# A change to a kernel

A Trainium2 kernel in raw Bass. Each change is traced through the code before it is run; then its result is given, and at the end why.

## The reference

~~~python
import numpy as np
import jax
import jax.numpy as jnp
def _softmax(x, axis=-1):
    return jax.nn.softmax(x, axis=axis)
def _gelu(x):
    return jax.nn.gelu(x, approximate=True)
def _silu(x):
    return jax.nn.silu(x)
def _sigmoid(x):
    return jax.nn.sigmoid(x)
def _layernorm(x, axis=-1, eps=1e-05):
    m = jnp.mean(x, axis=axis, keepdims=True)
    v = jnp.var(x, axis=axis, keepdims=True)
    return (x - m) / jnp.sqrt(v + eps)
def _scatter_add(tgt, idx, src, axis=0):
    return tgt.at[idx].add(src)
def _segment_sum(src, seg, n):
    return jax.ops.segment_sum(src, seg, n)
kernel_name = 'mk_adj_resnorm_d1_adj_r2_fc2b85'
def setup_inputs(seed: int=0):
    np.random.seed(seed)
    _w = jnp.asarray
    def _rec_inputs():
        import jax
        import jax.numpy as jnp
        _gk = jax.random.key(seed)
        x = -0.000929 + 1 * jax.random.normal(jax.random.fold_in(_gk, 1), (8192, 128), jnp.float32)
        _a = jax.random.bernoulli(jax.random.fold_in(_gk, 2), 0.000488281, (8192, 8192))
        _a = jnp.logical_or(_a, jnp.eye(8192, dtype=bool))
        _af = _a.astype(jnp.float32)
        _af = _af * jax.random.uniform(jax.random.fold_in(_gk, 3), (8192, 8192), jnp.float32, 0.05, 1)
        adj = _af
        return (x, adj)
    x, adj = _rec_inputs()
    def _L0_gnn_setup():
        import jax, jax.numpy as jnp
        import numpy as np
        N, D = (4096, 128)
        key = jax.random.key(seed)
        k1, k2 = jax.random.split(key)
        h = jax.random.normal(k1, (N, D), dtype=jnp.float32)
        adj = jax.random.uniform(k2, (N, N), dtype=jnp.float32)
        I = jnp.eye(N, dtype=jnp.float32)
        lambda_ = jnp.array(1.0, dtype=jnp.float32)
        return {'h': h, 'adj': adj, 'I': I, 'lambda_': lambda_}
    _L0_gnn_all = _L0_gnn_setup()
    _L0_gnn_in = {k: v for k, v in _L0_gnn_all.items() if k in ('lambda_',)}
    del _L0_gnn_all
    return {'x': x, 'adj': adj, 'L0_gnn_lambda_': _L0_gnn_in['lambda_']}
def reference(x, adj, L0_gnn_lambda_):
    import jax
    import jax.numpy as jnp
    def _L0_gnn_ref(h, adj, I, lambda_):
        import jax, jax.numpy as jnp
        import numpy as np
        N, D = (4096, 128)
        lambda_max = 1.0 + jax.nn.relu(lambda_)
        alpha = (2.0 * lambda_max - 2.0) / lambda_max
        beta = 2.0 / lambda_max
        Ak = alpha * I + beta * adj
        row_sum = Ak.sum(axis=1)
        d_inv_sqrt = jnp.power(row_sum, -0.5)
        d_inv_sqrt = jnp.where(jnp.isinf(d_inv_sqrt), 0.0, d_inv_sqrt)
        A = d_inv_sqrt[:, None] * Ak * d_inv_sqrt[None, :]
        return A @ h
    eye = jnp.eye(8192, dtype=adj.dtype)
    x = _layernorm(x + _L0_gnn_ref(x, adj, eye, L0_gnn_lambda_), axis=-1)
    return x
_drawn_inputs = setup_inputs
def setup_inputs(seed=0):
    import zlib
    import numpy as np
    out = dict(_drawn_inputs(seed))
    spreads = {}
    factors = {}
    for name, (base, spread) in spreads.items():
        noise = np.random.default_rng([zlib.crc32(name.encode()), seed]).standard_normal(out[name].shape)
        drawn = base * np.exp(spread * noise) if base else spread * noise
        out[name] = jnp.asarray(drawn.astype(out[name].dtype))
    for name, factor in factors.items():
        out[name] = (out[name] * factor).astype(out[name].dtype)
    return out
~~~

## The kernel

This version passes the check below. Parts that the changes do not touch are left out, as marked.

~~~python
from contextlib import ExitStack
import concourse.bass as bass
from concourse import mybir
ALU = mybir.AluOpType
ACT = mybir.ActivationFunctionType
AXIS = mybir.AxisListType
F32 = mybir.dt.float32
F32R = mybir.dt.float32r
P = 128
K = 4
W = P * K
D = 128
HALF = 2 * W
EPS = 1e-5
SLOTS = 19
BAND = 3
HELD_MAX = 11
HELD_EARLY = 14
EARLY_TO = 6
LEAD = 4
BANKS = 3
LAG = 2
HI_BUFS = 4
SPLIT_FROM = 3
RESIDENT = 5
TURN_LAG = 2
STATS_LAG = 4
NORM_LAG = 9
LOAD_US = 2.49
X_US = 0.62
PLAIN_US = 1.73
SPLIT_US = 1.41
HI_US = 1.06
LO_US = 1.2
GATHER_US = 0.65
FLAT_US = 2.1
SUM_US = 2.4
MARGIN_US = 0.3
FIRST_FINAL = (5, 6)
DEFERRED = ("scale", "ready", "parts")
FINAL_CHAIN = {0: "scale", 1: "ready", 2: "parts"}
SCALES_AT = 4
FLAT_FROM = 11
WIDE_FROM = 11
WIDE_SLOTS = 2
LATE_Y = (13, 14)
def due_step(r, c, np_):
    if c == np_ - 5:
        return np_ - 4 + r % 2
    if c == np_ - 4 and r < 4:
        return np_ - 2
    return c if c < np_ - 4 else np_ - 1
class Block:
    def __init__(self, r, c, flat=False):
        self.r, self.c, self.flat = r, c, flat
        self.sum_no = self.flat_no = self.piece = None
        self.opens = False
        self.m = None
        self.halves = []
        self.slot = self.round = None
        self.after_sum = self.after_flat = self.after_product = None
class Item:
    def __init__(self, r, blocks):
        self.r, self.blocks = r, blocks
        self.g = self.before = self.bank = self.resident = None
class RowSum:
    def __init__(self, r):
        self.r, self.g, self.bank = r, None, None
def y_before(c):
    if c in LATE_Y:
        return None
    return c - 2 if c - 2 not in LATE_Y else c - 4
class Step:
    def __init__(self, t, np_, kept, places):
        self.t = t
        row = t + 1
        self.ups = [Block(row, c, (row, c) not in places) for c in range(np_ - 1, t, -1)] if row < np_ else []
        self.flats = [b for b in self.ups if b.flat]
        for j, b in enumerate(self.flats):
            b.piece = j
        self.sums = [b for b in self.ups if not b.flat]
        if self.sums:
            self.sums[0].opens = True
        self.ups = self.flats + self.sums
        held, below, again = [], [], []
        for r in range(row if t >= 0 else 0):
            due = [c for c in range(r, t + 1) if (c if (r, c) in kept else due_step(r, c, np_)) == t]
            if due:
                item = Item(r, [kept.get((r, c)) or Block(r, c) for c in due])
                (held if due == [t] and (r, t) in kept else again).append(item)
        if t >= 0:
            below = [Item(r, [Block(r, t)]) for r in range(row, np_)]
        if row == np_:
            again.sort(key=lambda x: (x.r not in FIRST_FINAL, x.r < np_ - RESIDENT, x.r))
        self.held, self.below, self.again = held, below, again
        self.items = held + below + again
        self.order = self.arrange()
    def arrange(self):
        ups = [("sum", b) for b in self.ups]
        held = [("mul", x) for x in self.held]
        rest = [("mul", x) for x in self.below + self.again]
        order = []
        if self.below and ups:
            order += [ups.pop(0), rest.pop(0)]
        lead = min(LEAD - 1, len(ups))
        while lead or held:
            if lead:
                order.append(ups.pop(0))
                lead -= 1
            if held:
                order.append(held.pop(0))
        while ups:
            if rest:
                order.append(rest.pop(0))
            order.append(ups.pop(0))
        order += rest
        if not self.ups:
            return order
        row = self.t + 1
        at = max(i for i, e in enumerate(order) if e[0] == "sum") + 1
        if self.below:
            at = max(at, 4)
        out, todo = order[:at] + [("fold", row)], ["rows", "scale", "ready", "parts"]
        for e in order[at:]:
            out.append(e)
            if e[0] == "mul" and todo:
                out.append((todo.pop(0), row))
        return out + [(k, row) for k in todo]
class Plan:
    def __init__(self, np_):
        self.np_ = np_
        kept = {}
        places = self.choose(np_)
        self.steps = []
        for t in range(-1, np_):
            st = Step(t, np_, kept, places)
            self.steps.append(st)
            for b in st.sums:
                kept[(b.r, b.c)] = b
        self.number()
        self.place()
        self.split()
    def choose(self, np_):
        held = set()
        load = [0] * (np_ + 1)
        for d in range(np_):
            for r in range(min(np_ - d, FLAT_FROM)):
                span = range(r, r + d + 1)
                if d < BAND or all(load[s] < (HELD_EARLY if s <= EARLY_TO else HELD_MAX) for s in span):
                    held.add((r, r + d))
                    for s in span:
                        load[s] += 1
        return held
    def number(self):
        self.products, self.sums, self.flats, self.loads = [], [], [], []
        self.at, self.release = {}, {}
        self.last_lower, self.row_user = {}, {}
        self.gathers = []
        pos = 0
        for st in self.steps:
            for kind, e in st.order:
                pos += 1
                if kind == "sum":
                    if e.flat:
                        e.flat_no = len(self.flats)
                        self.flats.append(e)
                    else:
                        e.sum_no = len(self.sums)
                        self.sums.append(e)
                    self.loads.append(e)
                    self.at[e] = self.release[e] = pos
                elif kind == "rows":
                    x = self.row_user[e] = RowSum(e)
                    x.g = len(self.gathers)
                    self.gathers.append(x)
                    x.bank = x.g % BANKS
                elif kind == "mul":
                    if e.r >= self.np_ - RESIDENT:
                        e.resident = e.r - (self.np_ - RESIDENT)
                    else:
                        e.g = len(self.gathers)
                        e.before = next((v.g for v in reversed(self.gathers)
                                         if isinstance(v, Item) and v.r == e.r), None)
                        self.gathers.append(e)
                        e.bank = e.g % BANKS
                    for b in e.blocks:
                        b.m = len(self.products)
                        self.products.append(b)
                        if b not in self.at:
                            self.loads.append(b)
                            self.at[b] = pos
                        self.release[b] = pos
                        if b.c == b.r - 1:
                            self.last_lower[b.r] = e
        final = self.steps[-1]
        rotating = [x for x in final.items if x.g is not None]
        self.first_final = rotating[0].g
        self.turn_bank = (self.first_final + 2) % BANKS
        for i, x in enumerate(rotating):
            x.bank = (self.first_final + i % 2) % BANKS
    def split(self):
        self.halves, self.split_end, self.plain_end = [], {}, {}
        self.wide_half = None
        last_t = self.steps[-1].t
        dma, act, dve, pe = 5.0, 0.0, 0.0, 0.0
        ended, finished, landed, y_at, parts_at, scaled_at = {}, {}, {}, {}, {}, {}
        half_end, taken = [], [0.0] * len(self.gathers)
        seen = [0]
        self.estimate = {}
        def land(b):
            nonlocal dma
            dma = max(dma, ended.get(b.prev, 0.0) + 0.3) + LOAD_US
            landed[b] = dma + 1.0
        def gather_to(count):
            nonlocal dve
            while seen[0] < count:
                x = self.gathers[seen[0]]
                dve = max(dve, finished[x]) + GATHER_US
                taken[seen[0]] = dve
                seen[0] += 1
        def chain(kind, r):
            nonlocal dve, pe
            if kind == "fold":
                dve = max(dve, flat_end) + 1.2
                if r >= 1:
                    x = self.last_lower[r]
                    if x.g is not None:
                        gather_to(x.g + 1)
                    dve = max(dve, finished[x]) + 0.65
                scaled_at[r] = dve
            elif kind == "rows":
                pe = max(pe, scaled_at[r] + 0.1) + 0.5
                finished[self.row_user[r]] = pe + 0.2
            elif kind == "scale":
                gather_to(self.row_user[r].g + 1)
                dve += 0.7
                self.estimate[r] = dve
                scaled_at[r] = dve + 1.3
            elif kind == "ready":
                dve = max(dve, scaled_at[r]) + 0.8
                y_at[r] = dve
            elif kind == "parts":
                dve += 1.0
                parts_at[r] = dve
        def choose(b, st, first):
            nonlocal act, dve, pe
            oldest = st.t if st.ups else st.t - 1
            begin = max(pe, landed[b])
            if first and first.g is not None and self.bank_free(first) > 0:
                begin = max(begin, taken[self.bank_free(first) - 1])
            best = None
            for n in ((2,) if b.c < oldest else (0, 1, 2) if b.c >= SPLIT_FROM else (0,)):
                a, v, p = act, dve, begin if n == 2 else max(begin, y_at[b.c])
                p += PLAIN_US * (2 - n)
                ends = []
                for i in range(n):
                    m = len(half_end) + i
                    bufs = HI_BUFS + (2 * WIDE_SLOTS if st.t >= WIDE_FROM else 0)
                    old = (half_end + ends)[m - bufs] if m >= bufs else 0.0
                    a = max(a, landed[b], old) + HI_US
                    v = max(v, a + 0.1) + LO_US
                    p = max(p, v + MARGIN_US, parts_at[b.c]) + SPLIT_US
                    ends.append(p)
                if best is None or p < best[0]:
                    best = p, a, v, n, ends
            pe, act, dve, n, ends = best
            half_end.extend(ends)
            ended[b] = pe
            if n and self.wide_half is None and st.t >= WIDE_FROM:
                self.wide_half = len(self.halves)
            for h in range(2 - n, 2):
                b.halves.append((h, len(self.halves)))
                self.halves.append(2 * b.m + h + 1)
            if n:
                self.split_end[b.c] = 2 * b.m + 2
            if n < 2:
                self.plain_end[b.c] = 2 * b.m + 2
        flat_end = 0.0
        for st in self.steps[:-1]:
# ... lines 280 to 299 left out
        final = self.steps[-1]
        items = [e for _, e in final.order]
        blocks = [(e, b) for e, x in enumerate(items) for b in x.blocks]
        ends = {e: q for q, (e, _) in enumerate(blocks)}
        for q, (e, b) in enumerate(blocks):
            if b not in landed:
                land(b)
            choose(b, final, items[e] if b is items[e].blocks[0] else None)
            if b is items[e].blocks[-1]:
                dma += X_US
            if q in FINAL_CHAIN:
                chain(FINAL_CHAIN[q], last_t)
# ... lines 312 to 314 left out
            for f, end in ends.items():
                if end == q:
                    finished[items[f]] = pe + 0.2
                if end + LAG == q and items[f].g is not None:
                    gather_to(items[f].g + 1)
                if end + TURN_LAG == q:
                    pe += 0.45
                if end + STATS_LAG == q:
                    dve += 2.25
                if end + NORM_LAG == q:
                    act += 1.65
        self.estimate["end"] = pe + 9
        last = {}
        self.hi_user = []
        for n in range(len(self.halves)):
            self.hi_user.append(last.get(self.hi_buf(n)))
            last[self.hi_buf(n)] = n
    def hi_buf(self, n):
        return n % HI_BUFS if n < self.wide_half else (n - self.wide_half) % (HI_BUFS + 2 * WIDE_SLOTS)
    def bank_free(self, x):
        return x.g - (BANKS - 1) if x.g < self.first_final + 2 else x.g - (BANKS - 2)
    def place(self):
        last = [None] * SLOTS
        rounds = [0] * SLOTS
        free = set(range(SLOTS))
        self.wide = self.y_late = None
        wide = {b for st in self.steps if st.t >= WIDE_FROM for x in st.items for b in x.blocks}
        self.epi, self.epi_before = [], []
        opening = {x.blocks[0]: e for e, (_, x) in enumerate(self.steps[-1].order) if e % K == 0}
        y_late = {b for st in self.steps if st.t + 1 >= LATE_Y[0] for x in st.items for b in x.blocks}
        def freed(s):
            return self.release[last[s]] if last[s] else 0
        for b in self.loads:
            if b in opening:
                s = min(free, key=freed)
                self.epi.append(s)
                self.epi_before.append(last[s])
                free -= {s}
            if self.wide is None and b in wide:
                self.wide = sorted(free, key=freed)[:WIDE_SLOTS]
                self.wide_before = [last[s] for s in self.wide]
                free -= set(self.wide)
            if self.y_late is None and b in y_late and b.sum_no is None:
                self.y_late = min(free, key=freed)
                self.y_late_before = last[self.y_late]
                free -= {self.y_late}
            s = min(free, key=freed)
            assert freed(s) < self.at[b]
            b.prev = last[s]
            if last[s]:
                if last[s].m is not None:
                    b.after_product = 2 * last[s].m + 2
                elif last[s].flat:
                    b.after_flat = last[s].flat_no + 1
                else:
                    b.after_sum = last[s].sum_no + 1
            rounds[s] += 1
            b.slot, b.round = s, rounds[s]
            last[s] = b
def flat_parts(j, n):
    run, parts = n * W, []
    lo, end = j * K * W, (j + 1) * K * W
    while lo < end:
        k = lo // run
        hi = min((k + 1) * run, end)
        parts.append((k, lo // (K * W) - k * run // (K * W), lo - j * K * W, hi - j * K * W))
        lo = hi
    return parts
def gnn_resnorm(nc, x, adj, flat, lam, out):
    N = x.shape[0]
    NP = N // W
    LAST = NP - 1
    plan = Plan(NP)
    flat_of = {st.t + 1: len(st.flats) for st in plan.steps}
    flat_from = {r: sum(flat_of[q] for q in range(r)) for r in flat_of}
    PARTS = max((p[1] + 1 for r, n in flat_of.items() for j in range(n) for p in flat_parts(j, n)), default=1)
    held_sums = {st.t + 1: len(st.sums) for st in plan.steps}
    sums_to = {st.t + 1: sum(len(v.sums) for v in plan.steps if v.t <= st.t) for st in plan.steps}
    final = plan.steps[-1]
    final_items = [e for _, e in final.order]
    final_blocks = [(e, b) for e, x in enumerate(final_items) for b in x.blocks]
    ends = {e: q for q, (e, _) in enumerate(final_blocks)}
    first_resident = NP - RESIDENT
    adj_rows = adj.rearrange("c r p f -> (c r p) f")
    x_rows = x.rearrange("(r p k) d -> (r p) (k d)", p=P, k=K)
    out_rows = out.rearrange("(r p k) d -> (r p) (k d)", p=P, k=K)
    with ExitStack() as ctx:
        def sb(name, shape, dtype=F32):
            return ctx.enter_context(nc.sbuf_tensor(name, shape, dtype))
        def ps(name, shape):
            return ctx.enter_context(nc.psum_tensor(name, shape, F32))
        def sem(name):
            return ctx.enter_context(nc.semaphore(name))
        acc = sb("acc", [P, first_resident * W])
        part = sb("part", [P, HALF])
        y = sb("y", [P, 2, W])
        y_hi = sb("y_hi", [P, 2, W], F32R)
        y_lo = sb("y_lo", [P, 2, W], F32R)
        hi = sb("hi", [P, HI_BUFS, HALF], F32R)
        neg_half = sb("neg_half", [P, K])
        neg_one = sb("neg_one", [P, K])
        ident = sb("ident", [P, P])
        lam_sb = sb("lam_sb", [P, 1])
        coef = sb("coef", [P, 8])
        alpha, beta = coef[:, 4:5], coef[:, 3:4]
        rs = sb("rs", [P, 5, K])
        flat_sum = sb("flat_sum", [P, 2, K, PARTS])
        flat_all = sb("flat_all", [P, K])
        row_all = sb("row_all", [P, K])
        base = sb("base", [P, K])
        d_all = sb("d_all", [P, NP * K])
        eps = sb("eps", [P, NP * K])
        nbr = sb("nbr", [P, NP * K])
        last_eps = sb("last_eps", [P, K])
        n = NP * K
        mv = part[:, :2 * n].rearrange("p (e k v) -> p e k v", k=K, v=2)
        rstd = part[:, 2 * n:3 * n].rearrange("p (e k) -> p e k", k=K)
        shift = part[:, 3 * n:4 * n].rearrange("p (e k) -> p e k", k=K)
        stats = part[:, 4 * n:4 * n + 12 * K].rearrange("p (b k v) -> p b k v", b=2, k=K)
        var_eps = sb("var_eps", [P, K])
        nmean = sb("nmean", [P, K])
        with ExitStack() as early:
            slots = [early.enter_context(nc.sbuf_tensor(f"slot{s}", [P, K * W], F32)) for s in range(SLOTS)]
        slots_r = [sb(f"slot_r{s}", [P, K * W], F32R) for s in range(SLOTS)]
        prod = ps("prod", [P, BANKS * 512])
        resident = ps("resident", [P, RESIDENT * 512])
        slot_loaded = [sem(f"slot_loaded{s}") for s in range(SLOTS)]
        x_loaded = [sem(f"x_loaded{p}") for p in range(2)]
        xe_loaded = [sem(f"xe_loaded{e}") for e in range(NP)]
        lam_loaded = sem("lam_loaded")
        pool_set = sem("pool_set")
        ident_set = sem("ident_set")
        dve_chain = sem("dve_chain")
        pool_chain = sem("pool_chain")
        summed = sem("summed")
        flat_summed = sem("flat_summed")
        flat_cleared = sem("flat_cleared")
        folded = sem("folded")
        row_summed = sem("row_summed")
# ... lines 454 to 458 left out
        hi_ready = sem("hi_ready")
        lo_ready = sem("lo_ready")
        multiplied = sem("multiplied")
        gathered = sem("gathered")
        scales_ready = sem("scales_ready")
        staged = sem("staged")
        transposed = sem("transposed")
        mixed = sem("mixed")
        stats_done = sem("stats_done")
        norm_ready = sem("norm_ready")
        last_asked = sem("last_asked")
        last_scale = sem("last_scale")
        normed = sem("normed")
        last_normed = sem("last_normed")
        stored = sem("stored")
        def adj_block(b):
            if b.flat:
                return flat[flat_from[b.r] + b.piece]
            return adj_rows[(b.c * NP + b.r) * P:(b.c * NP + b.r + 1) * P, :]
        def row_bank(r):
            j = plan.row_user[r].bank
            return prod[:, j * 512:(j + 1) * 512]
        def y_part(c, lo):
            if c in LATE_Y:
                j = 2 * LATE_Y.index(c) + lo
                return slots_r[plan.y_late][:, j * W:(j + 1) * W]
            return (y_lo if lo else y_hi)[:, c % 2, :]
        def bank(x):
            if x.resident is not None:
                return resident[:, x.resident * 512:(x.resident + 1) * 512]
            return prod[:, x.bank * 512:(x.bank + 1) * 512]
        def hi_part(n, dtype=F32R):
            j = plan.hi_buf(n)
            if j < HI_BUFS:
                return hi[:, j, :] if dtype == F32R else hi[:, j, :].bitcast(F32)
            s, cols = plan.wide[(j - HI_BUFS) // 2], slice(j % 2 * HALF, (j % 2 + 1) * HALF)
            return slots_r[s][:, cols] if dtype == F32R else slots_r[s][:, cols].bitcast(F32)
        def panel(r):
            if r < first_resident:
                return acc[:, r * W:(r + 1) * W]
            j = final_items[(r - first_resident) % 2].r
            return acc[:, j * W:(j + 1) * W]
        def turned(e):
            j = plan.turn_bank
            return resident[:, :512] if e >= 4 and e % 2 == 0 else prod[:, j * 512:(j + 1) * 512]
        def wait_load(eng, b):
            eng.wait_ge(slot_loaded[b.slot], 16 * b.round)
        def slot_free(eng, b):
            if b.m is not None:
                eng.wait_ge(multiplied, 2 * b.m + 2)
            elif b.flat:
                eng.wait_ge(flat_summed, b.flat_no + 1)
            else:
                eng.wait_ge(summed, b.sum_no + 1)
        def own_x(e):
            return slots[plan.epi[e // K]][:, e % K * W:(e % K + 1) * W]
        def by_k(ap):
            return ap.rearrange("p (k d) -> p k d", k=K)
        block = ctx.enter_context(nc.Block())
        @block.sync
        def _(sp):
            def load_x(r):
                if r >= 2:
                    sp.wait_ge(y_ready, r - 1)
                    sp.wait_ge(multiplied, plan.plain_end.get(r - 2, 0))
                if r - 2 >= SPLIT_FROM:
                    sp.wait_ge(y_parts, r - 2 - SPLIT_FROM + 1)
                sp.dma_start(y[:, r % 2, :], x_rows[r * P:(r + 1) * P, :]).then_inc(x_loaded[r % 2], 16)
            def load(b):
                if b.after_sum is not None:
                    sp.wait_ge(summed, b.after_sum)
                if b.after_flat is not None:
                    sp.wait_ge(flat_summed, b.after_flat)
                if b.after_product is not None:
                    sp.wait_ge(multiplied, b.after_product)
                sp.dma_start(slots[b.slot][:, :], adj_block(b)).then_inc(slot_loaded[b.slot], 16)
            def load_own(e, x):
                slot_free(sp, plan.epi_before[e // K])
                sp.dma_start(own_x(e), x_rows[x.r * P:(x.r + 1) * P, :]).then_inc(xe_loaded[e], 16)
            sp.dma_start(lam_sb[:, :], lam[0:1, 0:1].to_broadcast([P, 1])).then_inc(lam_loaded, 16)
            load_x(0)
            for st in plan.steps:
                for n, (kind, e) in enumerate(st.order):
                    if kind == "sum":
                        load(e)
                    elif kind == "mul":
                        for b in e.blocks:
                            if b.sum_no is None:
                                load(b)
                        if st is final:
                            load_own(n, e)
                    if n == 8 and 0 <= st.t < LAST:
                        load_x(st.t + 1)
            for e, x in enumerate(final_items):
                if e < LAST:
                    sp.wait_ge(normed, e + 1)
                else:
                    sp.wait_ge(last_normed, 1)
                sp.dma_start(out_rows[x.r * P:(x.r + 1) * P, :], own_x(e)).then_inc(stored, 16)
            sp.wait_ge(stored, NP * 16)
        @block.tensor
        def _(pe):
            def product(x, b):
                p = b.c % 2
                first, last = b is x.blocks[0], b is x.blocks[-1]
                begins = first and (x.resident is None or b.c == 0)
                if len(b.halves) < 2:
                    pe.wait_ge(y_ready, b.c + 1)
                if first and x.resident is None and plan.bank_free(x) > 0:
                    pe.wait_ge(gathered, plan.bank_free(x))
                wait_load(pe, b)
# ... lines 570 to 572 left out
                for k in plain:
# ... lines 574 to 577 left out
                    if k % 2:
                        mm.then_inc(multiplied, 1)
                for h, n in b.halves:
                    pe.wait_ge(y_parts, b.c - SPLIT_FROM + 1)
                    pe.wait_ge(lo_ready, n + 1)
                    for j in range(2):
# ... lines 584 to 591 left out
                        mm = pe.matmul(bank(x), y_part(b.c, 1)[:, cols], hi_k, start=False, stop=(last and done == K),
                                       skip_group_check=x.resident is not None)
                    mm.then_inc(multiplied, 1)
            def row_sums(r):
                pe.wait_ge(folded, r + 1)
                if r == 0:
                    pe.wait_ge(ident_set, 1)
                if plan.bank_free(plan.row_user[r]) > 0:
                    pe.wait_ge(gathered, plan.bank_free(plan.row_user[r]))
                n = P if held_sums[r] else 1
                for k in range(K):
                    mm = pe.transpose(row_bank(r)[:, k * P:k * P + n], part[:n, k:W:K], ident[:n, :n])
                mm.then_inc(row_summed, 1)
            def turn(e):
                x = final_items[e]
                if x.resident is None:
                    pe.wait_ge(gathered, x.g + 1)
                else:
                    pe.wait_ge(staged, sum(v.resident is not None for v in final_items[:e + 1]))
                if e == 0:
                    pe.wait_ge(gathered, plan.first_final)
# ... lines 613 to 637 left out
        def _(dve):
            link_count = [0]
            gather_count = [0]
            def link(ins):
                link_count[0] += 1
                ins.then_inc(dve_chain, 1)
                dve.wait_ge(dve_chain, link_count[0])
# ... lines 645 to 650 left out
            def block_sum(b):
                src = slots[b.slot][:, :]
                wait_load(dve, b)
                if b.opens:
                    if b.r >= 1:
                        dve.wait_ge(row_summed, b.r)
                    nc.vector.tensor_tensor(part[:, :], src[:, :HALF], src[:, HALF:], ALU.add).then_inc(summed, 1)
                else:
                    dve.wait_ge(summed, b.sum_no)
                    link(nc.vector.tensor_tensor(part[:, :], part[:, :], src[:, :HALF], ALU.add))
                    nc.vector.tensor_tensor(part[:, :], part[:, :], src[:, HALF:], ALU.add).then_inc(summed, 1)
            def split_lo(b):
                for h, n in b.halves:
                    cols = slice(h * HALF, (h + 1) * HALF)
                    dve.wait_ge(hi_ready, n + 1)
                    nc.vector.tensor_tensor(slots_r[b.slot][:, cols], slots[b.slot][:, cols],
                                            hi_part(n, F32), ALU.subtract).then_inc(lo_ready, 1)
            def gather(x):
                if x.resident is None:
                    if x.before is not None:
                        dve.wait_ge(gathered, x.before + 1)
                    dve.wait_ge(multiplied, 2 * x.blocks[-1].m + 2)
                    nc.vector.tensor_tensor(panel(x.r), panel(x.r), bank(x), ALU.add).then_inc(gathered, 1)
            def gather_to(count):
                while gather_count[0] < count:
                    gather(plan.gathers[gather_count[0]])
                    gather_count[0] += 1
            def low_row(r):
# ... lines 679 to 683 left out
                else:
                    dve.wait_ge(multiplied, 2 * x.blocks[-1].m + 2)
                    lower = bank(x)
                if held_sums[r]:
                    dve.wait_ge(summed, sums_to[r])
                    return nc.vector.tensor_tensor(part[0:1, :W], part[0:1, :W], lower[0:1, :], ALU.add)
                dve.wait_ge(row_summed, r)
                return nc.vector.tensor_copy(part[0:1, :W], lower[0:1, :])
            def fold(r):
                if flat_of[r]:
                    dve.wait_ge(flat_summed, flat_from[r] + flat_of[r])
                    link(nc.vector.tensor_reduce(flat_all[:, :], flat_sum[:, r % 2, :, :], AXIS.X, ALU.add))
                    nc.vector.memset(flat_sum[:, r % 2, :, :], 0.0).then_inc(flat_cleared, 1)
                    nc.vector.tensor_scalar(base[:, :], flat_all[:, :], beta, alpha, ALU.mult, ALU.add)
                if held_sums[r]:
                    dve.wait_ge(summed, sums_to[r])
                    ins = nc.vector.tensor_tensor(part[:, :W], part[:, :W], part[:, W:], ALU.add)
                    if r >= 1:
# ... lines 702 to 723 left out
            def ready(r):
                dve.wait_ge(pow_done, r + 1)
                d = d_all[:, r * K:(r + 1) * K]
                link(nc.vector.tensor_tensor(d, rs[:, 4, :], rs[:, 3, :], ALU.mult))
                dve.wait_ge(x_centred, r + 1)
                v = by_k(y[:, r % 2, :])[:, :, 1:]
                nc.vector.tensor_tensor(v, v, d.unsqueeze(2).to_broadcast([P, K, D - 1]), ALU.mult).then_inc(y_ready, 1)
            def parts(r):
                if r >= SPLIT_FROM:
                    dve.wait_ge(y_ready, r + 1)
                    if r in LATE_Y:
                        slot_free(dve, plan.y_late_before)
                    elif plan.split_end.get(y_before(r), 0):
                        dve.wait_ge(multiplied, plan.split_end[y_before(r)])
                    link(nc.vector.tensor_copy(y_part(r, 0), y[:, r % 2, :]))
                    nc.vector.tensor_tensor(y_part(r, 1), y[:, r % 2, :], y_part(r, 0).bitcast(F32),
                                            ALU.subtract).then_inc(y_parts, 1)
# ... lines 741 to 790 left out
            def row_scales():
                dve.wait_ge(y_ready, NP)
                link(nc.vector.tensor_tensor(eps[:, :], d_all[:, :], d_all[:, :], ALU.mult))
                link(nc.vector.tensor_scalar(eps[:, :], eps[:, :], alpha, 1.0, ALU.mult, ALU.add))
                link(nc.vector.reciprocal(eps[:, :], eps[:, :]))
                link(nc.vector.scalar_tensor_tensor(nbr[:, :], d_all[:, :], beta, eps[:, :], ALU.mult, ALU.mult))
                link(nc.vector.scalar_tensor_tensor(eps[:, :], eps[:, :], EPS, eps[:, :], ALU.mult, ALU.mult))
                nc.vector.tensor_scalar(eps[:, :], eps[:, :], 1e-37, None, ALU.max).then_inc(scales_ready, 1)
                dve.wait_ge(scales_ready, 1)
            for q, (e, b) in enumerate(final_blocks):
# ... lines 801 to 823 left out
            def link(ins):
                link_count[0] += 1
                ins.then_inc(pool_chain, 1)
                pool.wait_ge(pool_chain, link_count[0])
# ... lines 828 to 835 left out
            def centre(r):
                pool.wait_ge(x_loaded[r % 2], 16 * (r // 2 + 1))
                v = by_k(y[:, r % 2, :])
                link(nc.gpsimd.tensor_tensor(v[:, :, 1:], v[:, :, 1:], v[:, :, 0:1].to_broadcast([P, K, D - 1]),
                                             ALU.subtract))
                nc.gpsimd.memset(v[:, :, 0:1], 1.0).then_inc(x_centred, 1)
            def power(r):
                pool.wait_ge(pow_asked, r + 1)
                nc.gpsimd.tensor_tensor(rs[:, 4, :], rs[:, 2, :], neg_half[:, :], ALU.pow).then_inc(pow_done, 1)
            def norm_scales(e):
                r = final_items[e].r
                pool.wait_ge(stats_done, e + 1)
                link(nc.gpsimd.tensor_tensor(var_eps[:, :], mv[:, e, :, 1], eps[:, r * K:(r + 1) * K], ALU.add))
                nc.gpsimd.tensor_tensor(nmean[:, :], mv[:, e, :, 0], neg_one[:, :], ALU.mult)
                link(nc.gpsimd.tensor_tensor(rstd[:, e, :], var_eps[:, :], neg_half[:, :], ALU.pow))
                nc.gpsimd.tensor_tensor(shift[:, e, :], nmean[:, :], rstd[:, e, :],
                                        ALU.mult).then_inc(norm_ready, 1)
# ... lines 853 to 863 left out
        def _(act):
            def split_hi(b):
                for h, n in b.halves:
                    wait_load(act, b)
                    if plan.hi_user[n] is not None:
                        act.wait_ge(multiplied, plan.halves[plan.hi_user[n]])
                    elif plan.hi_buf(n) >= HI_BUFS:
                        slot_free(act, plan.wide_before[(plan.hi_buf(n) - HI_BUFS) // 2])
                    nc.scalar.activation(hi_part(n), slots[b.slot][:, h * HALF:(h + 1) * HALF],
                                         ACT.Copy).then_inc(hi_ready, 1)
            def flat_sums(b):
                wait_load(act, b)
                if b.r >= 2:
                    act.wait_ge(flat_cleared, b.r - 1)
                for k, j, lo, hi_ in flat_parts(b.piece, flat_of[b.r]):
                    part_of = slots[b.slot][:, lo:hi_]
                    ins = nc.scalar.activation(part_of, part_of, ACT.Copy, accum_out=flat_sum[:, b.r % 2, k, j:j + 1])
                ins.then_inc(flat_summed, 1)
            def stage(x):
                act.wait_ge(transposed, x.resident + 1)
                act.wait_ge(multiplied, 2 * x.blocks[-1].m + 2)
                nc.scalar.activation(panel(x.r), bank(x), ACT.Copy).then_inc(staged, 1)
            def normalise(e):
                z = own_x(e)
                act.wait_ge(norm_ready, e + 1)
                for k in range(K):
                    ins = nc.scalar.activation(z[:, k * D:(k + 1) * D], z[:, k * D:(k + 1) * D], ACT.Identity,
                                               bias=shift[:, e, k:k + 1], scale=rstd[:, e, k:k + 1])
                ins.then_inc(normed, 1)
            act.wait_ge(pool_set, 1)
            for st in plan.steps[:-1]:
                for kind, e in st.order:
                    if kind == "sum":
                        if e.flat:
                            flat_sums(e)
                    elif kind == "mul":
                        for b in e.blocks:
                            split_hi(b)
            for q, (e, b) in enumerate(final_blocks):
                split_hi(b)
                for f, end in ends.items():
                    if end + 1 == q and final_items[f].resident is not None:
                        stage(final_items[f])
                    if end + NORM_LAG == q and f < LAST:
                        normalise(f)
            for f, end in ends.items():
                if end + 1 >= len(final_blocks) and final_items[f].resident is not None:
                    stage(final_items[f])
                if end + NORM_LAG >= len(final_blocks) and f < LAST:
                    normalise(f)
def kernel(x, adj, L0_gnn_lambda_):
    import numpy as np
    import concourse.bacc as bacc
    from concourse.bass_utils import run_bass_kernel_spmd
    x, adj, lam = np.asarray(x), np.asarray(adj), np.asarray(L0_gnn_lambda_)
    NP = x.shape[0] // W
    blocks = adj.reshape(NP, W, NP, P, K).transpose(2, 0, 3, 4, 1).reshape(NP, NP, P, K * W)
    flats = []
    for st in Plan(NP).steps:
        if st.flats:
            rows = adj[(st.t + 1) * W:(st.t + 2) * W].reshape(P, K, NP, W)[:, :, [b.c for b in st.flats], :]
            flats.append(rows.reshape(P, len(st.flats), K * W).transpose(1, 0, 2))
    arrays = {"x_dram": np.ascontiguousarray(x), "adj_dram": np.ascontiguousarray(blocks),
              "flat_dram": np.ascontiguousarray(np.concatenate(flats)),
              "lam_dram": np.ascontiguousarray(lam.reshape(1, 1))}
    nc = bacc.Bacc("TRN2", target_bir_lowering=False, num_devices=1)
    args = [nc.dram_tensor(n, a.shape, mybir.dt.from_np(a.dtype), kind="ExternalInput").ap()
            for n, a in arrays.items()]
    out = nc.dram_tensor("out_dram", x.shape, F32, kind="ExternalOutput").ap()
    gnn_resnorm(nc, *args, out)
    r = run_bass_kernel_spmd(nc, [arrays], core_ids=[0])
    return r.results[0]["out_dram"]
~~~

## The check

Each version is built for the chip and then run in the instruction-level simulator with its race detector on. The run must end, and the outputs must be finite and agree with the reference within bounds. A version can fail by a data race, a semaphore race, a deadlock, NaN or inf, wrong values, a read of memory that it has not written, or a refusal by the build. The simulator fills memory that was never written with NaN and refuses most reads of bytes that still belong to an earlier tile.

## Change 1, to the kernel above

~~~diff
--- before.py
+++ after.py
@@ -27,15 +27,18 @@
 STATS_LAG = 4
 NORM_LAG = 9
 LOAD_US = 2.49
+PAIR_US = 4.9
+PAIR_TO = 6
+PAIR_LEAD = 8
 X_US = 0.62
-PLAIN_US = 1.73
-SPLIT_US = 1.41
-HI_US = 1.06
-LO_US = 1.2
-GATHER_US = 0.65
+PLAIN_US = 1.71
+SPLIT_US = 1.395
+HI_US = 1.05
+LO_US = 1.14
+GATHER_US = 0.62
 FLAT_US = 2.1
-SUM_US = 2.4
-MARGIN_US = 0.3
+SUM_US = 2.35
+MARGIN_US = .1
 FIRST_FINAL = (5, 6)
 DEFERRED = ("scale", "ready", "parts")
 FINAL_CHAIN = {0: "scale", 1: "ready", 2: "parts"}
@@ -57,8 +60,8 @@
         self.opens = False
         self.m = None
         self.halves = []
-        self.slot = self.round = None
-        self.after_sum = self.after_flat = self.after_product = None
+        self.slot = self.prev = self.lead = self.mate = self.at_dram = None
+        self.turn = 0
 class Item:
     def __init__(self, r, blocks):
         self.r, self.blocks = r, blocks
@@ -209,8 +212,14 @@
         self.estimate = {}
         def land(b):
             nonlocal dma
-            dma = max(dma, ended.get(b.prev, 0.0) + 0.3) + LOAD_US
-            landed[b] = dma + 1.0
+            if b in landed:
+                return
+            both = [b, b.mate] if b.mate else [b]
+            for v in both:
+                dma = max(dma, ended.get(v.prev, 0.0) + 0.3)
+            dma += PAIR_US if b.mate else LOAD_US
+            for v in both:
+                landed[v] = dma + 1.0
         def gather_to(count):
             nonlocal dve
             while seen[0] < count:
@@ -335,7 +344,13 @@
         return x.g - (BANKS - 1) if x.g < self.first_final + 2 else x.g - (BANKS - 2)
     def place(self):
         last = [None] * SLOTS
-        rounds = [0] * SLOTS
+        turns = [0] * SLOTS
+        self.pairs, self.singles = [], []
+        step_of = {}
+        for st in self.steps:
+            for kind, e in st.order:
+                for b in [e] if kind == "sum" else e.blocks if kind == "mul" else []:
+                    step_of.setdefault(b, st.t)
         free = set(range(SLOTS))
         self.wide = self.y_late = None
         wide = {b for st in self.steps if st.t >= WIDE_FROM for x in st.items for b in x.blocks}
@@ -344,7 +359,7 @@
         y_late = {b for st in self.steps if st.t + 1 >= LATE_Y[0] for x in st.items for b in x.blocks}
         def freed(s):
             return self.release[last[s]] if last[s] else 0
-        for b in self.loads:
+        for i, b in enumerate(self.loads):
             if b in opening:
                 s = min(free, key=freed)
                 self.epi.append(s)
@@ -358,19 +373,30 @@
                 self.y_late = min(free, key=freed)
                 self.y_late_before = last[self.y_late]
                 free -= {self.y_late}
-            s = min(free, key=freed)
-            assert freed(s) < self.at[b]
-            b.prev = last[s]
-            if last[s]:
-                if last[s].m is not None:
-                    b.after_product = 2 * last[s].m + 2
-                elif last[s].flat:
-                    b.after_flat = last[s].flat_no + 1
-                else:
-                    b.after_sum = last[s].sum_no + 1
-            rounds[s] += 1
-            b.slot, b.round = s, rounds[s]
-            last[s] = b
+            if b.lead:
+                continue
+            at = self.at[b]
+            mate = next((v for v in self.loads[i + 1:i + 4] if not v.lead and step_of[v] == step_of[b] <= PAIR_TO
+                         and (v.flat, v.sum_no is None) == (b.flat, b.sum_no is None)), None)
+            twos = [s for s in free if s % 2 == 0 and s + 1 in free
+                    and max(freed(s), freed(s + 1)) + PAIR_LEAD <= at]
+            if mate and twos:
+                s = min(twos, key=lambda v: max(freed(v), freed(v + 1)))
+                b.mate, b.at_dram = mate, len(self.pairs)
+                self.pairs.append((b, mate))
+            else:
+                s = min(free, key=freed)
+                if step_of[b] <= PAIR_TO:
+                    s = max((v for v in free if freed(v) + PAIR_LEAD <= at), default=s,
+                            key=lambda v: (freed(v ^ 1) if v ^ 1 in free else at, -freed(v)))
+                mate, b.at_dram = None, len(self.singles)
+                self.singles.append(b)
+            turns[s] += 1
+            for v, to in ((b, s), (mate, s + 1)):
+                if v:
+                    assert freed(to) < at
+                    v.slot, v.prev, v.lead, v.turn = to, last[to], b, turns[s]
+                    last[to] = v
 def flat_parts(j, n):
     run, parts = n * W, []
     lo, end = j * K * W, (j + 1) * K * W
@@ -380,7 +406,7 @@
         parts.append((k, lo // (K * W) - k * run // (K * W), lo - j * K * W, hi - j * K * W))
         lo = hi
     return parts
-def gnn_resnorm(nc, x, adj, flat, lam, out):
+def gnn_resnorm(nc, x, pairs, singles, lam, out):
     N = x.shape[0]
     NP = N // W
     LAST = NP - 1
@@ -395,7 +421,6 @@
     final_blocks = [(e, b) for e, x in enumerate(final_items) for b in x.blocks]
     ends = {e: q for q, (e, _) in enumerate(final_blocks)}
     first_resident = NP - RESIDENT
-    adj_rows = adj.rearrange("c r p f -> (c r p) f")
     x_rows = x.rearrange("(r p k) d -> (r p) (k d)", p=P, k=K)
     out_rows = out.rearrange("(r p k) d -> (r p) (k d)", p=P, k=K)
     with ExitStack() as ctx:
@@ -434,8 +459,11 @@
         var_eps = sb("var_eps", [P, K])
         nmean = sb("nmean", [P, K])
         with ExitStack() as early:
-            slots = [early.enter_context(nc.sbuf_tensor(f"slot{s}", [P, K * W], F32)) for s in range(SLOTS)]
-        slots_r = [sb(f"slot_r{s}", [P, K * W], F32R) for s in range(SLOTS)]
+            twos = [early.enter_context(nc.sbuf_tensor(f"slot{s}", [P, min(2, SLOTS - s), K * W], F32))
+                    for s in range(0, SLOTS, 2)]
+        twos_r = [sb(f"slot_r{s}", [P, min(2, SLOTS - s), K * W], F32R) for s in range(0, SLOTS, 2)]
+        slots = [twos[s // 2][:, s % 2, :] for s in range(SLOTS)]
+        slots_r = [twos_r[s // 2][:, s % 2, :] for s in range(SLOTS)]
         prod = ps("prod", [P, BANKS * 512])
         resident = ps("resident", [P, RESIDENT * 512])
         slot_loaded = [sem(f"slot_loaded{s}") for s in range(SLOTS)]
@@ -471,10 +499,6 @@
         normed = sem("normed")
         last_normed = sem("last_normed")
         stored = sem("stored")
-        def adj_block(b):
-            if b.flat:
-                return flat[flat_from[b.r] + b.piece]
-            return adj_rows[(b.c * NP + b.r) * P:(b.c * NP + b.r + 1) * P, :]
         def row_bank(r):
             j = plan.row_user[r].bank
             return prod[:, j * 512:(j + 1) * 512]
@@ -502,7 +526,7 @@
             j = plan.turn_bank
             return resident[:, :512] if e >= 4 and e % 2 == 0 else prod[:, j * 512:(j + 1) * 512]
         def wait_load(eng, b):
-            eng.wait_ge(slot_loaded[b.slot], 16 * b.round)
+            eng.wait_ge(slot_loaded[b.lead.slot], 16 * b.turn)
         def slot_free(eng, b):
             if b.m is not None:
                 eng.wait_ge(multiplied, 2 * b.m + 2)
@@ -525,13 +549,15 @@
                     sp.wait_ge(y_parts, r - 2 - SPLIT_FROM + 1)
                 sp.dma_start(y[:, r % 2, :], x_rows[r * P:(r + 1) * P, :]).then_inc(x_loaded[r % 2], 16)
             def load(b):
-                if b.after_sum is not None:
-                    sp.wait_ge(summed, b.after_sum)
-                if b.after_flat is not None:
-                    sp.wait_ge(flat_summed, b.after_flat)
-                if b.after_product is not None:
-                    sp.wait_ge(multiplied, b.after_product)
-                sp.dma_start(slots[b.slot][:, :], adj_block(b)).then_inc(slot_loaded[b.slot], 16)
+                if b.lead is not b:
+                    return
+                for v in (b, b.mate):
+                    if v and v.prev:
+                        slot_free(sp, v.prev)
+                if b.mate:
+                    sp.dma_start(twos[b.slot // 2][:, :, :], pairs[b.at_dram]).then_inc(slot_loaded[b.slot], 16)
+                else:
+                    sp.dma_start(slots[b.slot], singles[b.at_dram]).then_inc(slot_loaded[b.slot], 16)
             def load_own(e, x):
                 slot_free(sp, plan.epi_before[e // K])
                 sp.dma_start(own_x(e), x_rows[x.r * P:(x.r + 1) * P, :]).then_inc(xe_loaded[e], 16)
@@ -917,14 +943,16 @@
     from concourse.bass_utils import run_bass_kernel_spmd
     x, adj, lam = np.asarray(x), np.asarray(adj), np.asarray(L0_gnn_lambda_)
     NP = x.shape[0] // W
-    blocks = adj.reshape(NP, W, NP, P, K).transpose(2, 0, 3, 4, 1).reshape(NP, NP, P, K * W)
-    flats = []
-    for st in Plan(NP).steps:
-        if st.flats:
-            rows = adj[(st.t + 1) * W:(st.t + 2) * W].reshape(P, K, NP, W)[:, :, [b.c for b in st.flats], :]
-            flats.append(rows.reshape(P, len(st.flats), K * W).transpose(1, 0, 2))
-    arrays = {"x_dram": np.ascontiguousarray(x), "adj_dram": np.ascontiguousarray(blocks),
-              "flat_dram": np.ascontiguousarray(np.concatenate(flats)),
+    plan = Plan(NP)
+    flat_of = {st.t + 1: [b.c for b in st.flats] for st in plan.steps}
+    def laid(b):
+        if b.flat:
+            row = adj[b.r * W:(b.r + 1) * W].reshape(P, K, NP, W)[:, :, flat_of[b.r], :]
+            return row.reshape(P, -1, K * W)[:, b.piece, :]
+        return adj[b.r * W:(b.r + 1) * W, b.c * W:(b.c + 1) * W].T.reshape(P, K * W)
+    arrays = {"x_dram": np.ascontiguousarray(x),
+              "pair_dram": np.stack([np.stack([laid(a), laid(b)], axis=1) for a, b in plan.pairs]),
+              "single_dram": np.stack([laid(b) for b in plan.singles]),
               "lam_dram": np.ascontiguousarray(lam.reshape(1, 1))}
     nc = bacc.Bacc("TRN2", target_bir_lowering=False, num_devices=1)
     args = [nc.dram_tensor(n, a.shape, mybir.dt.from_np(a.dtype), kind="ExternalInput").ap()
~~~

### Trace

1. The diff in order.
 - Timing constants change, and `PAIR_US`, `PAIR_TO`, `PAIR_LEAD` appear; these feed `split` and `place`.
 - `Block` loses `round` and the `after_*` fields; it gains `prev`, `lead`, `mate`, `at_dram`, `turn`.
 - `land` prices two blocks as one load.
 - `place` puts pairs of blocks in slots s, s+1 (s even) and fills `pairs` and `singles`.
 - The slot tensors become ten two-slot tensors `twos` and `twos_r`; `slots` and `slots_r` become views.
 - `adj_block` goes; `wait_load` waits on the lead's semaphore; `load` issues one DMA per lead.
 - The host builds `pair_dram` and `single_dram` instead of `adj_dram` and `flat_dram`.

2. Space and aliasing. Before: 19 × 8192 = 155648 bytes per partition. After: nine tensors of 2 × 8192 and one of `min(2, SLOTS - s)` = 1 × 8192, again 155648. The early stack closes and `twos_r` asks for the same sizes in the same sequence, as the old code did slot by slot. `twos[s // 2][:, s % 2, :]` gives [128, 2048] at byte 0 or 8192 of the tensor, so slot s sits where it sat within the run. No growth.

3. Operand forms. `slots[b.slot][:, h * HALF:(h + 1) * HALF]` now slices an access pattern rather than a handle; `x_rows[...]` and `panel(r)[...]`-style views are already used that way. The partition step is still dim 0 and the free step 1. The Trainium skill's rule that partitions come from dim 0 alone is kept. The pair DMA writes `twos[b.slot // 2][:, :, :]`, [128, 2, 2048], from `pairs[i]`, whose host shape is `np.stack([laid(a), laid(b)], axis=1)` = [128, 2, 2048]. Index 0 goes to the even slot (lead), index 1 to s+1 (mate), as `((b, s), (mate, s + 1))` says. Slot 18 never leads a pair, since 19 is not in `free`.

4. Host data. For a non-flat block the old layout was (c, r, p, k, w): partition p, column k·512+w holds adj[r·512+w, c·512+4p+k]. New: `adj[rows, cols].T.reshape(P, K * W)`, where row 4p+k of the transpose lands at partition p, column k·512+w. Equal. For a flat block, `rows.reshape(P, len, K*W)` piece j becomes `row.reshape(P, -1, K * W)[:, b.piece, :]`, the same bytes. Argument order x, pairs, singles, lam matches `arrays`. Two `Plan(NP)` objects are built; ties resolve over sets of small integers and the remaining sets serve membership tests only, so `at_dram` numbers agree between them.

5. Is every block loaded once, before its consumer? `self.loads` is filled in the order of `st.order`, which is the order the SP loop walks. A mate comes from `self.loads[i + 1:i + 4]`, hence later than its lead; the lead's DMA brings it early and `if b.lead is not b: return` skips its turn. Leads of either kind reach `load`: sums and flats by "sum", streaming blocks by `b.sum_no is None`. No block is missed.

6. First trips. At t = -1, row 0 loads 16 blocks from position 1. All `freed` are 0, and `0 + PAIR_LEAD <= at` is false until position 8, so the first seven are singles in the least-freed slots, 0 to 6. From 8 on, an even free pair such as 8, 9 can serve. The first block of slot 0 has turn 1 and waits 16; a pair in 8, 9 sets turn 1 and both blocks wait `slot_loaded[8]` >= 16. `slot_loaded[9]` is untouched, and `turns[9]` too, so a later single in 9 waits 16 on it. Counts agree.

7. Can one semaphore have two DMAs in flight? The skill's DMA page warns that two DMAs sharing a semaphore can satisfy a wait early. The second DMA led by slot s is issued after `slot_free(sp, v.prev)` for slot s. Slot s's occupants form a chain: each one's consumer waits for its load, and the next load waits for that consumer. The earlier lead's consumer therefore saw the full 16·turn before the second DMA starts. The new case is the mate: its consumer may wait on `slot_loaded[s]` >= 16·turn when slot s is already refilled. The count can only be higher then, and 16·turn was reached by the pair's own DMA alone. The wait is sound.

8. Overwrites. The pair DMA touches slots s and s+1; `for v in (b, b.mate)` waits for both `prev`. The removed waits were `summed`, `flat_summed` and `multiplied` with the values m, flat_no, sum_no; `slot_free` forms the same ones: 2m+2, flat_no+1, sum_no+1. A held block has m set by the time code is emitted. Its earlier sum on VectorE precedes its product through `y_ready` or `y_parts` of column c ≥ r. Nothing is left unguarded.

9. Does placing a mate early break the slot assertion or deadlock? Held blocks counted at a step number at most `HELD_EARLY` = 14 in early steps, leaving about five streaming slots; a mate occupies one slot a few positions early. At worst the intermediate block then takes `min(free, key=freed)`, which need only satisfy `freed(to) < at`. A full count over every step is not formed here, so a small risk of assertion remains. For deadlock: pair slots were released at least 8 positions before, and singles up to step 6 prefer the same; only the default falls back to the oldest slot, as before. Each load waits only for releases at earlier positions. VectorE's gather order in left-out lines is not guessed at.

10. Later reservations. `wide` starts at step 11, `y_late` at step 12, the `epi` slots in the final step; pairs stop at `step_of <= 6`. The `continue` for mates comes after these checks and cannot skip them. No pair can take a reserved slot, and all reservations still record `last[s]`.

11. Split decisions. New timings alter n per block. Can this break waits? `plain_end`, `split_end`, `hi_user` and `wide_half` are all computed from the chosen halves. Blocks with `b.c < oldest` are still forced to n = 2, so `load_x(t + 1)` never waits for a plain product of column t-1 in step t. `parts_at[b.c]` is read for every column ≥ 3 that is tried, so in the planned order the parts chain comes before those products. In `land`, `ended.get(None, 0.0)` is safe and the early return stops double pricing. Precision is that of the existing plain or split forms.

12. Weighing. No fault is found. The riskiest new access is the mate's read under the lead's semaphore after the lead's slot is refilled; `eng.wait_ge(slot_loaded[b.lead.slot], 16 * b.turn)` with the two-sided `slot_free` closes it. Residual doubt lies in the slot assertion and the changed interleaving across left-out lines. The forecast is a pass.

Verdict before the run: it passes the check (chance of passing: 80 in 100).

### Result

The version passed the check. It also gave the right result on a Trainium2 chip.

## Why change 1 passed

A near version read memory that it had not written, or went out of bounds:

~~~text
RuntimeError: Attempt to read data for sbuf tensor slot0 (id: 29) accessed memory that's potentially conflicting with
  - slot (line 456, 
~~~

From that version to this one (the hunks that bear on the fault; 11 others are left out):

~~~diff
--- before.py
+++ after.py
@@ -454,8 +460,9 @@
         nmean = sb("nmean", [P, K])
         with ExitStack() as early:
-            slot = early.enter_context(nc.sbuf_tensor("slot", [P, SLOTS, K * W], F32))
-        with ExitStack() as early:
-            slots = [early.enter_context(nc.sbuf_tensor(f"slot{s}", [P, K * W], F32)) for s in range(SLOTS)]
-        slots_r = [sb(f"slot_r{s}", [P, K * W], F32R) for s in range(SLOTS)]
+            twos = [early.enter_context(nc.sbuf_tensor(f"slot{s}", [P, min(2, SLOTS - s), K * W], F32))
+                    for s in range(0, SLOTS, 2)]
+        twos_r = [sb(f"slot_r{s}", [P, min(2, SLOTS - s), K * W], F32R) for s in range(0, SLOTS, 2)]
+        slots = [twos[s // 2][:, s % 2, :] for s in range(SLOTS)]
+        slots_r = [twos_r[s // 2][:, s % 2, :] for s in range(SLOTS)]
         prod = ps("prod", [P, BANKS * 512])
         resident = ps("resident", [P, RESIDENT * 512])
@@ -545,15 +552,11 @@
                 if b.lead is not b:
                     return
-                both = sorted([b, b.mate], key=plan.source) if b.mate else [b]
-                for v in both:
-                    if v.prev:
+                for v in (b, b.mate):
+                    if v and v.prev:
                         slot_free(sp, v.prev)
-                s, i = both[0].slot, plan.source(both[0])
                 if b.mate:
-                    ds, di = both[1].slot - s, plan.source(both[1]) - i
-                    into, block = slot[:, s:s + ds + 1:ds, :], adj_blocks[:, i:i + di + 1:di, :]
+                    sp.dma_start(twos[b.slot // 2][:, :, :], pairs[b.at_dram]).then_inc(slot_loaded[b.slot], 16)
                 else:
-                    into, block = slot[:, s, :], adj_blocks[:, i, :]
-                sp.dma_start(into, block).then_inc(slot_loaded[b.slot], 16)
+                    sp.dma_start(slots[b.slot], singles[b.at_dram]).then_inc(slot_loaded[b.slot], 16)
             def load_own(e, x):
                 slot_free(sp, plan.epi_before[e // K])
~~~

The easiest place to break is the identity of the bytes that a pair load writes. One DMA must span two slots, while the printed readers of the loaded bytes go through `slots[...]`.

The lines `twos = [early.enter_context(nc.sbuf_tensor(f"slot{s}", ...` and `slots = [twos[s // 2][:, s % 2, :] for s in range(SLOTS)]` make each slot a view of the same tensor that `sp.dma_start(twos[b.slot // 2][:, :, :], pairs[b.at_dram])` fills. A single load goes to `slots[b.slot]`, again a view of that tensor.

The near version allocated one tensor `slot`, closed its stack, and then allocated separate `slot{s}` tensors over the freed bytes. Loads wrote `slot[:, s, :]` or a two-slot slice of it; consumers read `slots[b.slot]`. The simulator refused a read of `slot0` as conflicting with `slot`. The message is cut, so the reading instruction is not named; likely it is the first consumer of slot 0. The deciding rule comes from the message and the check: most reads of bytes belonging to another tensor are refused.

Timing also holds. The DMA waits for both `prev` blocks, and both consumers wait on the lead's semaphore at `16 * b.turn`. The next DMA on that semaphore is ordered behind the lead's consumer, so no two are in flight on it.

The trace in hindsight. Two details are false, and neither changes the verdict. Step 1 counts ten two-slot tensors; there are nine, and one of a single slot, as step 2 says. Step 10 has the `wide` reservation start at step 11. `place` makes it at the first load that is in `wide`, and that set includes held blocks loaded earlier: the first is block (8, 12), loaded for its sum at step 7. Pairs stop at step 6, so the conclusion of step 10 stands. The forecast was right. Steps 7 and 8 carry the synchronisation: one semaphore per lead slot, and `slot_free` on both previous occupants. Step 2 (views of `twos`) and step 3 (the pair DMA writes `twos[b.slot // 2][:, :, :]`) hold the facts that keep writer and reader on one tensor. Yet neither asks under which name the bytes were written, the point where the near version failed; step 2 argues only from addresses, which coincided there too.

Step 9 left the placement assertion uncounted and step 12 carried that doubt; the passing build settles it, as it does the space of step 2. Interleaving across left-out lines was also left open; the simulator and chip runs finished with right results.

To carry over. When a load is widened to span several buffers, check that the wide destination and the readers' views come from one tensor allocation. An overlay alone is allowed, as `twos_r` over `twos` shows; most reads under one allocation of bytes written under another laid over it are refused by this simulator, though the addresses match.
